# A change to a kernel

A Trainium2 kernel in raw Bass. Each change is traced through the code before it is run; then its result is given, and at the end why.

## The inputs

From the reference program:

~~~python
kernel_name = 'mk_gnn_resnorm_d4_gnn_r8_7cdd4b'
~~~

The reference program's inputs, by name, type and shape:

~~~text
x: float32 [6250, 256]
src: int32 [100000]
dst: int32 [100000]
edge_weight: float32 [100000]
node_vec: float32 [6250]
L0_gnn_weight: float32 [256, 256]
L0_gnn_b: float32 [256]
L1_gnn_gat_w: float32 [256, 256]
L1_gnn_gat_a_src: float32 [4, 64]
L1_gnn_gat_a_tgt: float32 [4, 64]
L1_gnn_gat_b: float32 [256]
L1_gnn_ln_local_g: float32 [256]
L1_gnn_ln_local_b: float32 [256]
L1_gnn_ln_global_g: float32 [256]
L1_gnn_ln_global_b: float32 [256]
L1_gnn_ln2_g: float32 [256]
L1_gnn_ln2_b: float32 [256]
L1_gnn_in_proj_w: float32 [512, 256]
L1_gnn_conv_w: float32 [256, 4]
L1_gnn_conv_b: float32 [256]
L1_gnn_x_proj_w: float32 [48, 256]
L1_gnn_dt_proj_w: float32 [256, 16]
L1_gnn_dt_proj_b: float32 [256]
L1_gnn_A_log: float32 [256, 16]
L1_gnn_D_param: float32 [256]
L1_gnn_out_proj_w: float32 [256, 256]
L1_gnn_wl: float32 [256, 256]
L1_gnn_wg: float32 [256, 256]
L1_gnn_ff1_w: float32 [512, 256]
L1_gnn_ff1_b: float32 [512]
L1_gnn_ff2_w: float32 [256, 512]
L1_gnn_ff2_b: float32 [256]
L2_gnn_W_left: float32 [512, 256]
L2_gnn_b_left: float32 [256]
L2_gnn_W_right: float32 [256, 256]
L3_gnn_W1: float32 [256, 256]
L3_gnn_a1_src: float32 [4, 64]
L3_gnn_a1_dst: float32 [4, 64]
L3_gnn_b1: float32 [256]
L3_gnn_ln_g: float32 [256]
L3_gnn_ln_b: float32 [256]
L3_gnn_W2: float32 [256, 256]
L3_gnn_a2_src: float32 [1, 256]
L3_gnn_a2_dst: float32 [1, 256]
L3_gnn_b2: float32 [256]
~~~

## The kernel

This version passes the check below. Parts that the changes do not touch are left out, as marked.

~~~python
from contextlib import ExitStack, contextmanager
import concourse.bass as bass
from concourse import mybir
F32 = mybir.dt.float32
I32 = mybir.dt.int32
U8 = mybir.dt.uint8
BF16 = mybir.dt.bfloat16
ALU = mybir.AluOpType
ACT = mybir.ActivationFunctionType
AX = mybir.AxisListType
ENG = mybir.EngineType
P = 128
N = 6250
E = 100000
D = 256
KD = D // P
T = -(-N // P)
# ... lines 18 to 25 left out
SB = 23
NS = EC // SB
HEADS = 4
HC = D // HEADS
EPS = 1e-5
# ... lines 31 to 36 left out
def wait_alone(eng, passed, sem, value):
    eng.wait_ge(sem, value)
    eng.sem_inc(passed, 1)
# ... lines 40 to 42 left out
        self.passed = self.sem("passed")
    def sem(self, name):
        s = self.nc.alloc_semaphore(f"{self.name}_{name}")
        self.sems.append(s)
        return s
    def sb(self, name, shape, dt=F32):
        return self.mem.enter_context(self.nc.sbuf_tensor(f"{self.name}_{name}", shape, dt))
# ... lines 50 to 60 left out
class Chain:
    def __init__(self, eng, sem, base=0):
        self.eng, self.sem, self.base, self.n = eng, sem, base, 0
    def __call__(self, ins):
        self.n += 1
        ins.then_inc(self.sem, 1)
        self.eng.wait_ge(self.sem, self.base + self.n)
def bc(ap, axis, n):
    shape = list(ap.shape)
    return ap.unsqueeze(axis).broadcast_to(shape[:axis] + [n] + shape[axis:])
def row_bc(dram, n=P):
    return dram.unsqueeze(0).broadcast_to([n, *dram.shape])
def constants(nc, c):
    with Stage(nc, "const") as st:
        made, cast = st.sem("made"), st.sem("cast")
# ... lines 76 to 97 left out
class Scatter:
    def __init__(self, st, e, row, listed, weighted=False):
# ... lines 100 to 102 left out
        self.copied, self.go, self.sent = st.sem("copied"), st.sem("go"), [st.sem(f"sent{k}") for k in range(2)]
    def batch(self, pool, k, it, first=False):
        cols = bass.ts(it * 2 + k, SB)
# ... lines 106 to 112 left out
        for to, src in parts:
# ... lines 114 to 130 left out
def place_edges(nc, c, src, dst, weight, e_dst, tiles_src, tiles_dst, by_src, by_dst):
    with Stage(nc, "place") as st:
# ... lines 133 to 156 left out
        chunked, ended, ge_set, placed, chain, iotas = (st.sem(x) for x in ("chunked", "ended", "ge_set", "placed", "chain", "iotas"))
# ... lines 158 to 253 left out
def tiles_of_batch(nc, e, engine, batch, lo=0, hi=B):
    return nc.values_load_multi_w_load_instructions(
        e.tile_row[0:1, bass.ds(batch * B + lo, hi - lo)], engines=[engine], min_val=0, max_val=T - 1)[1]
def load_edges(nc, name, listed, e):
    with Stage(nc, "load" + name) as st:
        raw = st.sb("raw", [P, CH + 1, LW])
        got, chain = st.sem("got"), st.sem("chain")
# ... lines 261 to 274 left out
def edge_pass(nc, c, name, e, table, acc, heads=0, weighted=False, edtab=None, top=None):
# ... lines 276 to 279 left out
    with Stage(nc, name) as st:
# ... lines 281 to 286 left out
        staged, go, gfree, oh_set = (st.sem(x) for x in ("staged", "go", "gfree", "oh_set"))
        msg_set, agg, added, chain, zeroed = (st.sem(x) for x in ("msg_set", "agg", "added", "chain", "zeroed"))
# ... lines 289 to 301 left out
        with nc.Block() as block:
            @block.scalar
            def _(act):
                def stage_index(k, batch):
                    act.activation(stage[:, k % DEEP, :], e.index[:, bass.ts(batch, B)], ACT.Copy).then_inc(staged, 1)
# ... lines 307 to 309 left out
                def evacuate(k, batch):
                    act.wait_ge(trans, batch + 1)
                    act.activation(ohT[:, k % 2, :, :], p_T[k % 2][:, :, :], ACT.Copy).then_inc(evac, 1)
# ... lines 313 to 347 left out
                def transposes(k, batch):
                    pe.wait_ge(cast, batch + 1)
                    for j in range(B):
                        last = pe.transpose(p_T[k % 2][:, j, :], ohb[:, k % 2, j, :], c.identb[:, :])
                    last.then_inc(trans, 1)
# ... lines 353 to 472 left out
G = 7
NG = T // G
assert NG * G == T
class Group:
    def __init__(self, nc, c, st):
        self.nc, self.c, self.st = nc, c, st
        self.pT = st.ps("pT", [P, G + 1, KD, P])
        self.pO = st.ps("pO", [P, G + 1, D])
        self.pS = self.pO[:, G, :].rearrange("p (g s) -> p g s", s=32)
        self.eps = st.sb("eps", [P, 1])
# ... lines 483 to 486 left out
    def stats(self, link, src, done):
        dve = link.eng
        for i in range(G):
            link.n += 1
            dve.bn_stats(self.s6[:, i, :], src[:, i, :]).then_inc(link.sem, 1)
        dve.wait_ge(link.sem, link.n)
        for i in range(G):
            last = dve.bn_aggr(self.mv[:, i, :], self.s6[:, i, :])
            if i < G - 1:
                link.n += 1
                last.then_inc(link.sem, 1)
        last.then_inc(done, 1)
# ... lines 499 to 514 stand in the diff
    def transposes(self, pe, src, done):
        for i in range(G):
            for k in range(KD):
                last = pe.transpose(self.pT[:, i, k, :], src[:, i, k * P:(k + 1) * P], self.c.ident[:, :])
        last.then_inc(done, 1)
    def evacuate(self, act, dst, done):
        act.activation(dst, self.pT[:, 0:G, :, :].rearrange("p g k n -> p k g n"), ACT.Copy).then_inc(done, 1)
    def product(self, pe, pairs, done):
        for i in range(G):
            for n, (xT, w) in enumerate(pairs):
                last = pe.matmul(self.pO[:, i, :], xT[:, i, :], w, start=n == 0, stop=n == len(pairs) - 1)
        if done is not None:
            last.then_inc(done, 1)
def halves_of(w):
    return w.rearrange("(k p) n -> p k n", p=P)
def attention_columns(nc, c, name, wT, a_src, a_dst, heads, wa):
    ch = D // heads
    with Stage(nc, name) as st:
# ... lines 533 to 535 left out
        zero, got, made = st.sem("zero"), st.sem("got"), st.sem("made")
# ... lines 537 to 567 left out
def bounds(nc, name, es, edtab, heads, with_self=None):
    with Stage(nc, name) as st:
        m, top = st.sb("m", [P, heads]), st.sb("top", [P, heads])
        z = st.sb("z", [P, T, heads])
        m_set, top_set, z_set, w_set, chain = (st.sem(x) for x in ("m_set", "top_set", "z_set", "w_set", "chain"))
        with nc.Block() as block:
            @block.vector
            def _(dve):
                link = Chain(dve, chain)
                dve.tensor_reduce(m[:, :], es[:, :, :].rearrange("p t h -> p h t"), AX.X, ALU.max).then_inc(m_set, 1)
# ... lines 578 to 580 left out
                if with_self is not None:
                    link(dve.tensor_tensor(z[:, :, :], es[:, :, :], edtab[:, :, 0:heads], ALU.add))
                    link(dve.scalar_tensor_tensor(z[:, :, :], z[:, :, :], 0.2, z[:, :, :], ALU.mult, ALU.max))
                    dve.tensor_tensor(z[:, :, :], z[:, :, :], edtab[:, :, heads:2 * heads], ALU.subtract).then_inc(z_set, 1)
            @block.gpsimd
            def _(pool):
                pool.wait_ge(m_set, 1)
                pool.partition_all_reduce(top[:, :], m[:, :], P, bass.bass_isa.ReduceOp.max).then_inc(top_set, 1)
# ... lines 589 to 593 left out
            if with_self is not None:
                @block.scalar
                def _(act):
                    act.wait_ge(z_set, 1)
                    act.activation(with_self[:, :, :], z[:, :, :], ACT.Exp).then_inc(w_set, 1)
class Projection:
    def __init__(self, grp, w, wa, heads, table, es, edtab):
        st, self.grp, self.heads, self.table, self.es, self.edtab = grp.st, grp, heads, table, es, edtab
        self.w, self.wa = w, wa
        self.row = st.sb("row", [P, G, D + heads])
        self.xT = st.sb("pxT", [P, KD, G, P])
        self.turned, self.moved, self.made, self.rowed, self.kept, self.stored, self.row_free = (
            st.sem("p_" + x) for x in ("turned", "moved", "made", "rowed", "kept", "stored", "row_free"))
    def tensor(self, pe, it, src, ready):
        pe.wait_ge(ready, it + 1)
        self.grp.transposes(pe, src, self.turned)
        pe.wait_ge(self.moved, it + 1)
        self.grp.product(pe, [(self.xT[:, k], self.w[:, k, :]) for k in range(KD)], None)
        for i in range(G):
            for k in range(KD):
# ... lines 614 to 619 stand in the diff
        self.grp.evacuate(act, self.xT[:, :, :, :], self.moved)
        act.wait_ge(self.made, it + 1)
        act.wait_ge(self.row_free, it + 1)
        act.activation(self.row[:, :, 0:D], self.grp.pO[:, 0:G, :], ACT.Copy).then_inc(self.rowed, 1)
        act.activation(self.row[:, :, D:], self.grp.pS[:, 0:G, 0:self.heads], ACT.Copy).then_inc(self.rowed, 1)
    def vector(self, dve, it):
        h = self.heads
        dve.wait_ge(self.rowed, it * 2 + 2)
        dve.tensor_copy(self.es[:, bass.ts(it, G), :], self.grp.pS[:, 0:G, 0:h]).then_inc(self.kept, 1)
        dve.tensor_copy(self.edtab[:, bass.ts(it, G), 0:h], self.grp.pS[:, 0:G, h:2 * h]).then_inc(self.kept, 1)
        dve.wait_ge(self.kept, it * 2 + 2)
    def sync(self, sp, it):
        wait_alone(sp, self.grp.st.passed, self.rowed, it * 2 + 2)
        sp.dma_start(self.table.rearrange("(t p) w -> p t w", p=P)[:, bass.ts(it, G), :], self.row[:, :, :]).then_inc(self.stored, 16)
        wait_alone(sp, self.row_free, self.stored, it * 16 + 16)
def tiles_of(dram):
    return dram.rearrange("(t p) w -> p t w", p=P)
def layer0_nodes(nc, c, x, acc, xr, w0, b0, gat_wT, wa, table, es, edtab, noise, keyed, rank_i, seq):
    with Stage(nc, "node0") as st:
        grp = Group(nc, c, st)
        w_sb, wp_sb, b_sb = st.sb("w", [P, KD, D]), st.sb("wp", [P, KD, D]), st.sb("b", [P, D])
# ... lines 641 to 644 left out
        proj = Projection(grp, wp_sb, wa, HEADS, table, es, edtab)
        weights, x_got, rows_set, turned, moved, made, chain = (
            st.sem(x) for x in ("weights", "x_got", "rows_set", "turned", "moved", "made", "chain"))
        var, rooted, y_set, eps_set, kept = (st.sem(x) for x in ("var", "rooted", "y_set", "eps_set", "kept"))
        got, key_set, key_kept, back, ranks, rank_set, sent = (
            st.sem(x) for x in ("got", "key_set", "key_kept", "back", "ranks", "rank_set", "sent"))
        with nc.Block() as block:
            @block.sync
            def _(sp):
                sp.dma_start(key[:, :], noise).then_inc(got, 16)
                sp.dma_start(w_sb[:, :, :], halves_of(w0)).then_inc(weights, 16)
                sp.dma_start(wp_sb[:, :, :], halves_of(gat_wT)).then_inc(weights, 16)
                sp.dma_start(b_sb[:, :], row_bc(b0)).then_inc(weights, 16)
                sp.wait_ge(key_set, 1)
                sp.dma_start(keyed.rearrange("(p t) -> p t", t=T), key[:, :]).then_inc(key_kept, 16)
                sp.sem_inc(proj.row_free, 1)
                sp.dma_start(x_in[:, :, :], tiles_of(x)[:, 0:G, :]).then_inc(x_got, 16)
# ... lines 662 to 664 left out
                with sp.Fori(1, NG) as it:
                    wait_alone(sp, st.passed, kept, it)
                    sp.dma_start(x_in[:, :, :], tiles_of(x)[:, bass.ts(it, G), :]).then_inc(x_got, 16)
                    proj.sync(sp, it)
            @block.gpsimd
            def _(pool):
                pool.wait_ge(rank_set, 1)
                for t in range(T):
                    pool.indirect_dma_start(out=seq, out_offset=bass.IndirectOffsetOnAxis(ap=rank_i[:, t:t + 1], axis=0),
                                            in_=xr[:, t, :], in_offset=None).then_inc(sent, 16)
                pool.wait_ge(sent, 16 * T)
            @block.scalar
            def _(act):
                act.wait_ge(eps_set, 1)
                with act.Fori(0, NG) as it:
                    act.activation(rows[:, :, :], acc[:, bass.ts(it, G), 0:D], ACT.Copy).then_inc(rows_set, 1)
                    act.wait_ge(turned, it + 1)
                    grp.evacuate(act, aT[:, :, :, :], moved)
                    grp.root(act, it + 1, var, rooted)
                    proj.scalar(act, it)
            @block.tensor
            def _(pe):
                pe.wait_ge(weights, 48)
                with pe.Fori(0, NG) as it:
                    pe.wait_ge(rows_set, it + 1)
                    grp.transposes(pe, rows, turned)
# ... lines 691 to 696 stand in the diff
                jk = junk[:, :].rearrange("q (t p) -> q t p", t=T)
                order = Chain(dve, ranks)
                def rank_tile(t):
                    order(dve.tensor_scalar(jk[:, t:T, :], by[:, t:T, :], key[:, t:t + 1], 0.0, ALU.is_lt, ALU.add,
                                            accum_out=less[:, t:t + 1]))
                    order(dve.scalar_tensor_tensor(junk2[:, :], by[:, t, :], key[:, t:t + 1], c.before[:, :],
                                                   ALU.is_equal, ALU.mult, accum_out=tied[:, t:t + 1]))
                    if t:
# ... lines 705 to 709 left out
                dve.memset(grp.eps[:, :], EPS).then_inc(eps_set, 1)
                order(dve.memset(upto[:, :], 0.0))
                dve.wait_ge(got, 16)
                dve.tensor_tensor(key[:, :], key[:, :], acc[:, :, D], ALU.add).then_inc(key_set, 1)
                dve.wait_ge(key_set, 1)
                dve.wait_ge(weights, 48)
                link = Chain(dve, chain)
                for g in range(NG):
                    dve.wait_ge(x_got, g * 16 + 16)
                    dve.wait_ge(made, g + 1)
# ... lines 720 to 723 left out
                    dve.sem_inc(y_set, 1)
                    link(dve.tensor_copy(xr[:, bass.ts(g, G), :], y[:, :, :]))
                    dve.sem_inc(kept, 1)
# ... lines 727 to 738 left out
        self.sem, self.names = sem, names.split()
    def after(self, chunk, name):
        return chunk * len(self.names) + (self.names.index(name) + 1)
def mamba(nc, c, seq, w, out, e_dst, by_dst):
# ... lines 743 to 745 left out
    with Stage(nc, "mamba") as st:
# ... lines 747 to 768 left out
        (wts, setup, r_got, turned, projected, bc_made, dt_made, spread, dA_set, y_made, o_made, o_set, o_kept, out_free) = (
            st.sem(x) for x in ("wts", "setup", "r_got", "turned", "projected", "bc_made", "dt_made", "spread", "dA_set",
                                "y_made", "o_made", "o_set", "o_kept", "out_free"))
# ... lines 772 to 788 left out
        with nc.Block() as block:
            @block.sync
            def _(sp):
# ... lines 792 to 799 left out
                def load(i):
                    wait_alone(sp, st.passed, turned, i)
                    sp.dma_start(rows[:, :, :], chunk(seq, i)).then_inc(r_got, 16)
                def store(i):
                    wait_alone(sp, st.passed, o_set, i * 2 + 2)
                    sp.dma_start(chunk(out, i), y_out[:, :, :]).then_inc(o_kept, 16)
                    wait_alone(sp, out_free, o_kept, i * 16 + 16)
# ... lines 807 to 834 left out
                def transposes(j):
                    pe.wait_ge(r_got, j * 16 + 16)
                    for k in range(KD):
                        for s in range(SUB):
                            last = pe.transpose(pW[k][:, s * TR:(s + 1) * TR], rows[:, s, k * P:(k + 1) * P], ident[0:TR, 0:TR])
                    last.then_inc(turned, 1)
# ... lines 841 to 1127 left out
def denominators(nc, name, acc, edtab, heads, rden, top=None, w_self=None):
    with Stage(nc, name) as st:
        m = st.sb("m", [P, 1])
        z = st.sb("z", [P, T, heads])
        m_set, z_set, g_set, chain = (st.sem(x) for x in ("m_set", "z_set", "g_set", "chain"))
        with nc.Block() as block:
            if top is not None:
                @block.gpsimd
                def _(pool):
                    pool.partition_all_reduce(m[:, :], top[:, :], P, bass.bass_isa.ReduceOp.max).then_inc(m_set, 1)
                @block.scalar
                def _(act):
                    act.wait_ge(z_set, 1)
                    act.activation(z[:, :, :], z[:, :, :], ACT.Exp).then_inc(g_set, 1)
            @block.vector
            def _(dve):
                link = Chain(dve, chain)
                if top is not None:
                    dve.wait_ge(m_set, 1)
# ... lines 1147 to 1151 left out
                    link(dve.reciprocal(rden[:, :, :], z[:, :, :]))
                elif w_self is not None:
                    link(dve.tensor_tensor(z[:, :, :], acc[:, :, D:D + heads], w_self[:, :, :], ALU.add))
                    link(dve.tensor_scalar(z[:, :, :], z[:, :, :], 1e-37, None, ALU.max))
                    link(dve.reciprocal(rden[:, :, :], z[:, :, :]))
                else:
                    link(dve.tensor_scalar(z[:, :, :], acc[:, :, D:D + heads], 1.0, None, ALU.max))
                    link(dve.reciprocal(rden[:, :, :], z[:, :, :]))
def layer1_nodes(nc, c, acc, xr, rden, rank_i, y_seq, w, table):
    with Stage(nc, "node1") as st:
        grp = Group(nc, c, st)
        FF = 2 * D
        MF = FF // P
        wl, wg = st.sb("wl", [P, KD, D]), st.sb("wg", [P, KD, D])
        f1, f2, f1b = st.sb("f1", [P, KD, FF]), st.sb("f2", [P, MF, D]), st.sb("f1b", [P, MF])
# ... lines 1167 to 1183 stand in the diff
                for dst, src in ((wl[:, :, :], halves_of(w["wlT"])), (wg[:, :, :], halves_of(w["wgT"])),
                                 (f1[:, :, :], halves_of(w["ff1_wT"])), (f2[:, :, :], w["ff2_wT"].rearrange("(k p) n -> p k n", p=P))):
                    sp.dma_start(dst, src).then_inc(weights, 16)
# ... lines 1187 to 1197 stand in the diff
                    pool.wait_ge(staged, it + 1)
                    pool.sem_inc(go, 1)
                    for i in range(G):
                        pool.indirect_dma_start(out=yg[:, i, :], out_offset=None, in_=y_seq,
# ... lines 1202 to 1302 stand in the diff
            "weights", "summed", "x_set", "m_set", "turned", "moved", "made", "chain", "var", "rooted", "y_set"))
        with nc.Block() as block:
            @block.sync
            def _(sp):
                sp.dma_start(wl[:, :, :], halves_of(w_left)).then_inc(weights, 16)
                sp.dma_start(wr[:, :, :], halves_of(w_right)).then_inc(weights, 16)
                sp.dma_start(wp[:, :, :], halves_of(w1)).then_inc(weights, 16)
                sp.dma_start(b_sb[:, :], row_bc(b_left)).then_inc(weights, 16)
                sp.sem_inc(proj.row_free, 1)
                with sp.Fori(0, NG) as it:
# ... lines 1313 to 1357 stand in the diff
        wp = st.sb("wp", [P, KD, D])
        v = [st.sb(f"v{i}", [P, D]) for i in range(3)]
        hin, s, y = st.sb("hin", [P, G, D + HEADS]), st.sb("s", [P, G, D]), st.sb("y", [P, G, D])
        proj = Projection(grp, wp, wa, 1, table, es, edtab)
        weights, h_got, chain, var, rooted, y_set, used = (st.sem(x) for x in ("weights", "h_got", "chain", "var", "rooted", "y_set", "used"))
        with nc.Block() as block:
            @block.sync
            def _(sp):
                sp.dma_start(wp[:, :, :], halves_of(w2)).then_inc(weights, 16)
# ... lines 1367 to 1411 stand in the diff
        b_sb = st.sb("b", [P, D])
        hin, s, y = st.sb("hin", [P, G, D + 1]), st.sb("s", [P, G, D]), st.sb("y", [P, G, D])
        weights, h_got, chain, var, rooted, y_set, used, kept, y_free = (
            st.sem(x) for x in ("weights", "h_got", "chain", "var", "rooted", "y_set", "used", "kept", "y_free"))
        with nc.Block() as block:
            @block.sync
# ... lines 1418 to 1429 stand in the diff
                with act.Fori(0, NG) as it:
                    grp.root(act, it + 1, var, rooted)
            @block.vector
# ... lines 1433 to 1439 stand in the diff
                    dve.wait_ge(h_got, it * 16 + 16)
                    own_edge(dve, link, it, s, hin, acc, w_self, rden, 1)
                    dve.sem_inc(used, 1)
                    link(dve.tensor_tensor(s[:, :, :], s[:, :, :], bc(b_sb[:, :], 1, G), ALU.add))
# ... lines 1444 to 1451 stand in the diff
        self.ones, self.iota_i, self.iota, self.ident = sb("ones"), sb("iota_i", I32), sb("iota"), sb("ident")
        self.before, self.after, self.upto = sb("before"), sb("after"), sb("upto")
        self.identb = sb("identb", BF16)
def program(nc, a, out):
    dram = lambda name, shape: nc.dram_tensor(name, shape, F32).ap()
    by_src, by_dst = dram("by_src", (P * (CH + 1), LW)), dram("by_dst", (P * (CH + 1), LW))
    tab1, tab2, tab3, tab4 = (dram(n, (NP, w)) for n, w in (("tab1", D + HEADS), ("tab2", D), ("tab3", D + HEADS), ("tab4", D + 1)))
    keyed, seq, y_seq = dram("keyed", (NP,)), dram("seq", (NP, D)), dram("y_seq", (NP, D))
    l1 = {n[7:]: v for n, v in a.items() if n.startswith("L1_gnn_")}
    with ExitStack() as mem:
        sb = lambda n, s, dt=F32: mem.enter_context(nc.sbuf_tensor(n, s, dt))
        c = Constants(nc, mem)
        constants(nc, c)
        wa1, wa3, wa4 = sb("wa1", [P, KD, 2 * HEADS]), sb("wa3", [P, KD, 2 * HEADS]), sb("wa4", [P, KD, 2])
        attention_columns(nc, c, "att1", a["L1_gnn_gat_w"], a["L1_gnn_gat_a_src"], a["L1_gnn_gat_a_tgt"], HEADS, wa1)
# ... lines 1467 to 1469 left out
        es, edtab, rden, w_self = sb("es", [P, T, HEADS]), sb("edtab", [P, T, 2 * HEADS]), sb("rden", [P, T, HEADS]), sb("w_self", [P, T, HEADS])
        es4, edtab4, rden4, w_self4 = sb("es4", [P, T, 1]), sb("edtab4", [P, T, 2]), sb("rden4", [P, T, 1]), sb("w_self4", [P, T, 1])
        rank_i = sb("rank_i", [P, T], I32)
        tiles_src, tiles_dst = sb("tiles_src", [1, CX], I32), sb("tiles_dst", [1, CX], I32)
        e = Edges(nc, mem, "e")
        place_edges(nc, c, a["src"], a["dst"], a["edge_weight"], e, tiles_src, tiles_dst, by_src, by_dst)
        xr = sb("xr", [P, T, D])
        acc_shape = [P, T, D + HEADS]
        with nc.sbuf_tensor("acc0", acc_shape, F32) as acc:
# ... lines 1479 to 1487 left out
        acc = sb("acc", acc_shape)
# ... lines 1489 to 1537 left out
~~~

## The check

Each version is built for the chip and then run in the instruction-level simulator with its race detector on. The run must end, and the outputs must be finite and agree with the reference within bounds. A version can fail by a data race, a semaphore race, a deadlock, NaN or inf, wrong values, a read of memory that it has not written, or a refusal by the build. The simulator fills memory that was never written with NaN and refuses most reads of bytes that still belong to an earlier tile.

## Change 1, to the kernel above

~~~diff
--- before.py
+++ after.py
@@ -499,16 +499,17 @@
     def root(self, act, n, done, rooted):
         act.wait_ge(done, n)
         act.activation(self.dev[:, :], self.mv[:, :, 1], ACT.Sqrt, bias=self.eps[:, 0:1]).then_inc(rooted, 1)
-    def scale(self, link, n, dst, src, done, rooted, gain=None, shift=None):
+    def scale(self, link, n, dst, src, done, rooted, gain=None, shift=None, each=None):
         dve = link.eng
         dve.wait_ge(done, n)
         dve.wait_ge(rooted, n)
         link(dve.reciprocal(self.rstd[:, :], self.dev[:, :]))
         for i in range(G):
-            link.n += 1
+            link.n += not each
             dve.tensor_scalar(dst[:, i, :], src[:, i, :], self.mv[:, i, 0:1], self.rstd[:, i:i + 1],
-                              ALU.subtract, ALU.mult).then_inc(link.sem, 1)
-        dve.wait_ge(link.sem, link.n)
+                              ALU.subtract, ALU.mult).then_inc(each or link.sem, 1)
+        if not each:
+            dve.wait_ge(link.sem, link.n)
         if gain is not None:
             link(dve.tensor_tensor(dst, dst, bc(gain[:, :], 1, G), ALU.mult))
             link(dve.tensor_tensor(dst, dst, bc(shift[:, :], 1, G), ALU.add))
@@ -614,6 +615,7 @@
                 last = pe.matmul(self.grp.pS[:, i, 0:2 * self.heads], self.xT[:, k, i, :], self.wa[:, k, :],
                                  start=k == 0, stop=k == KD - 1)
         last.then_inc(self.made, 1)
+    def wait_taken(self, pe, it):
         pe.wait_ge(self.kept, it * 2 + 2)
     def scalar(self, act, it):
         act.wait_ge(self.turned, it + 1)
@@ -691,6 +693,7 @@
                     pe.wait_ge(moved, it + 1)
                     grp.product(pe, [(aT[:, k], w_sb[:, k, :]) for k in range(KD)], made)
                     proj.tensor(pe, it, y, y_set)
+                    proj.wait_taken(pe, it)
             @block.vector
             def _(dve):
                 by = keys[:, :].rearrange("q (p t) -> q t p", t=T)
@@ -1167,17 +1170,19 @@
         names = ("gat_b", "ln_local_g", "ln_local_b", "ln_global_g", "ln_global_b", "ff2_b", "ln2_g", "ln2_b")
         v = {n: st.sb(n, [P, D]) for n in names}
         ridx = st.sb("ridx", [P, G], I32)
-        yg = st.sb("yg", [P, G, D])
-        a, hl, x1 = st.sb("a", [P, G, D]), st.sb("hl", [P, G, D]), st.sb("x1", [P, G, D])
-        lT = st.sb("lT", [P, KD, G, P])
-        gT = st.sb("gT", [P, KD, G, P])
-        rT = st.sb("rT", [P, MF, G, P])
-        (weights, staged, go, y_got, chain, neg, pos_, var, rooted, hl_set, hg_set, turned, moved, gated, e_gate, h_set,
-         f_made, f_set, ff_made, out_set, kept, a_free) = (st.sem(x) for x in (
+        a, hl, yg, gate, h = (st.sb(x, [P, G, D]) for x in ("a", "hl", "yg", "gate", "h"))
+        lT, gT, rT = st.sb("lT", [P, KD, G, P]), st.sb("gT", [P, KD, G, P]), st.sb("rT", [P, MF, G, P])
+        (weights, staged, go, y_got, chain, neg, pos_, var, rooted, hl_set, hg_set, turned, moved, gated, gate_set, h_set,
+         f_made, f_set, ff_made, ff_taken, out_set, kept) = (st.sem(x) for x in (
              "weights", "staged", "go", "y_got", "chain", "neg", "pos", "var", "rooted", "hl_set", "hg_set", "turned",
-             "moved", "gated", "e_gate", "h_set", "f_made", "f_set", "ff_made", "out_set", "kept", "a_free"))
+             "moved", "gated", "gate_set", "h_set", "f_made", "f_set", "ff_made", "ff_taken", "out_set", "kept"))
         def hidden(m):
             return grp.pT[:, :, :, :].rearrange("p (u g) k n -> p u (g k) n", u=2)[:, m % 2, 0:G, :]
+        def pipeline(engine, begin, end):
+            begin(0)
+            with engine.Fori(0, NG - 1) as it:
+                end(it, lambda: begin(it + 1))
+            end(NG - 1, None)
         with nc.Block() as block:
             @block.sync
             def _(sp):
@@ -1187,11 +1192,10 @@
                 sp.dma_start(f1b[:, :], w["ff1_b"].rearrange("(k p) -> p k", p=P), allow_slow_non_contiguous=True).then_inc(weights, 16)
                 for n in names:
                     sp.dma_start(v[n][:, :], row_bc(w[n])).then_inc(weights, 16)
-                sp.sem_inc(a_free, 1)
                 with sp.Fori(0, NG) as it:
-                    wait_alone(sp, st.passed, out_set, it + 2)
-                    sp.dma_start(tiles_of(table)[:, bass.ts(it, G), :], a[:, :, :]).then_inc(kept, 16)
-                    wait_alone(sp, a_free, kept, it * 16 + 16)
+                    wait_alone(sp, st.passed, out_set, it * G + G)
+                    sp.dma_start(tiles_of(table)[:, bass.ts(it, G), :], xr[:, bass.ts(it, G), :]).then_inc(kept, 16)
+                sp.wait_ge(kept, 16 * NG)
             @block.gpsimd
             def _(pool):
                 with pool.Fori(0, NG) as it:
@@ -1202,101 +1206,133 @@
                                                 in_offset=bass.IndirectOffsetOnAxis(ap=ridx[:, i:i + 1], axis=0)).then_inc(y_got, 16)
             @block.scalar
             def _(act):
+                def stage_index(i):
+                    act.activation(ridx[:, :], rank_i[:, bass.ts(i, G)], ACT.Copy).then_inc(staged, 1)
+                def feed(i, m):
+                    act.wait_ge(f_made, i * MF + (m + 1))
+                    act.activation(rT[:, m, :, :], hidden(m), ACT.Relu, bias=f1b[:, m:m + 1]).then_inc(f_set, 1)
+                def exponential(i):
+                    act.wait_ge(neg, i + 1)
+                    act.activation(hl[:, :, :], hl[:, :, :], ACT.Exp).then_inc(pos_, 1)
+                def begin(i, between=None):
+                    for s, dst in enumerate((lT, gT)):
+                        act.wait_ge(turned, i * 3 + (s + 1))
+                        grp.evacuate(act, dst[:, :, :, :], moved)
+                    if between:
+                        between()
+                    act.wait_ge(gated, i + 1)
+                    act.activation(gate[:, :, :], grp.pO[:, 0:G, :], ACT.Sigmoid).then_inc(gate_set, 1)
+                def end(i, more):
+                    act.wait_ge(h_set, i + 1)
+                    if more:
+                        stage_index(i + 1)
+                    act.wait_ge(turned, i * 3 + 3)
+                    grp.evacuate(act, lT[:, :, :, :], moved)
+                    feed(i, 0)
+                    if more:
+                        exponential(i + 1)
+                    for m in range(1, MF):
+                        feed(i, m)
+                    if more:
+                        for s in range(2):
+                            grp.root(act, i * 4 + (3 + s), var, rooted)
+                        begin(i + 1, between=lambda: grp.root(act, i * 4 + 5, var, rooted))
+                        grp.root(act, i * 4 + 6, var, rooted)
+                    else:
+                        for s in range(2):
+                            grp.root(act, i * 4 + (3 + s), var, rooted)
                 act.wait_ge(weights, 16 * 13 + 1)
-                with act.Fori(0, NG) as it:
-                    act.wait_ge(out_set, it + 1)
-                    act.activation(ridx[:, :], rank_i[:, bass.ts(it, G)], ACT.Copy).then_inc(staged, 1)
-                    act.wait_ge(neg, it + 1)
-                    act.activation(hl[:, :, :], hl[:, :, :], ACT.Exp).then_inc(pos_, 1)
-                    grp.root(act, it * 4 + 1, var, rooted)
-                    act.wait_ge(turned, it * 3 + 1)
-                    grp.evacuate(act, lT[:, :, :, :], moved)
-                    grp.root(act, it * 4 + 2, var, rooted)
-                    act.wait_ge(turned, it * 3 + 2)
-                    grp.evacuate(act, gT[:, :, :, :], moved)
-                    act.wait_ge(gated, it + 1)
-                    act.activation(a[:, :, :], grp.pO[:, 0:G, :], ACT.Exp, scale=-1.0).then_inc(e_gate, 1)
-                    act.wait_ge(turned, it * 3 + 3)
-                    grp.evacuate(act, lT[:, :, :, :], moved)
-                    for m in range(MF):
-                        act.wait_ge(f_made, it * MF + (m + 1))
-                        act.activation(rT[:, m, :, :], hidden(m), ACT.Relu, bias=f1b[:, m:m + 1]).then_inc(f_set, 1)
-                    grp.root(act, it * 4 + 3, var, rooted)
-                    grp.root(act, it * 4 + 4, var, rooted)
+                stage_index(0)
+                exponential(0)
+                for s in range(2):
+                    grp.root(act, 1 + s, var, rooted)
+                begin(0)
+                with act.Fori(0, NG - 1) as it:
+                    end(it, True)
+                end(NG - 1, False)
             @block.tensor
             def _(pe):
-                pe.wait_ge(weights, 16 * 13 + 1)
-                with pe.Fori(0, NG) as it:
-                    pe.wait_ge(hl_set, it + 1)
+                def begin(i):
+                    pe.wait_ge(hl_set, i + 1)
                     grp.transposes(pe, hl, turned)
-                    pe.wait_ge(hg_set, it + 1)
-                    pe.wait_ge(moved, it * 3 + 1)
+                    pe.wait_ge(hg_set, i + 1)
+                    pe.wait_ge(moved, i * 3 + 1)
                     grp.transposes(pe, yg, turned)
-                    pe.wait_ge(moved, it * 3 + 2)
+                    pe.wait_ge(moved, i * 3 + 2)
+                    pe.wait_ge(ff_taken, i + 1)
                     grp.product(pe, [(lT[:, k], wl[:, k, :]) for k in range(KD)] + [(gT[:, k], wg[:, k, :]) for k in range(KD)], gated)
-                    pe.wait_ge(h_set, it + 1)
-                    grp.transposes(pe, hl, turned)
-                    pe.wait_ge(moved, it * 3 + 3)
+                def end(i, more):
+                    pe.wait_ge(h_set, i + 1)
+                    grp.transposes(pe, h, turned)
+                    pe.wait_ge(moved, i * 3 + 3)
                     for m in range(MF):
                         if m >= 2:
-                            pe.wait_ge(f_set, it * MF + (m - 1))
+                            pe.wait_ge(f_set, i * MF + (m - 1))
                         out = hidden(m)
                         for lo, hi in ((0, 4), (4, G)):
                             for k in range(KD):
                                 last = pe.matmul(out[:, lo:hi, :], f1[:, k, m * P:(m + 1) * P], lT[:, k, lo:hi, :], start=k == 0, stop=k == KD - 1)
                         last.then_inc(f_made, 1)
-                    pe.wait_ge(f_set, it * MF + MF)
+                    pe.wait_ge(f_set, i * MF + MF)
                     grp.product(pe, [(rT[:, m], f2[:, m, :]) for m in range(MF)], ff_made)
+                    if more:
+                        more()
+                pe.wait_ge(weights, 16 * 13 + 1)
+                pipeline(pe, begin, end)
             @block.vector
             def _(dve):
+                def begin(link, i, first):
+                    link(dve.tensor_tensor(a[:, :, :].rearrange("p g (h c) -> p g h c", h=HEADS),
+                                           acc[:, bass.ts(i, G), 0:D].rearrange("p g (h c) -> p g h c", h=HEADS),
+                                           bc(rden[:, bass.ts(i, G), :], 3, HC), ALU.mult))
+                    link(dve.tensor_tensor(a[:, :, :], a[:, :, :], xr[:, bass.ts(i, G), :], ALU.add))
+                    link(dve.tensor_tensor(a[:, :, :], a[:, :, :], bc(v["gat_b"][:, :], 1, G), ALU.add))
+                    dve.tensor_scalar(hl[:, :, :], a[:, :, :], 0.0, None, ALU.min).then_inc(neg, 1)
+                    dve.wait_ge(neg, i + 1)
+                    link(dve.tensor_scalar(a[:, :, :], a[:, :, :], 0.0, -1.0, ALU.max, ALU.add))
+                    dve.wait_ge(pos_, i + 1)
+                    link(dve.tensor_tensor(a[:, :, :], a[:, :, :], hl[:, :, :], ALU.add))
+                    grp.stats(link, a, var)
+                    grp.scale(link, first, hl[:, :, :], a, var, rooted, v["ln_local_g"], v["ln_local_b"])
+                    dve.sem_inc(hl_set, 1)
+                    dve.wait_ge(y_got, i * (16 * G) + 16 * G)
+                    link(dve.tensor_tensor(yg[:, :, :], yg[:, :, :], xr[:, bass.ts(i, G), :], ALU.add))
+                    grp.stats(link, yg, var)
+                    grp.scale(link, first + 1, yg[:, :, :], yg, var, rooted, v["ln_global_g"], v["ln_global_b"])
+                    dve.sem_inc(hg_set, 1)
+                def end(link, i, more):
+                    dve.wait_ge(moved, i * 3 + 2)
+                    link(dve.tensor_tensor(hl[:, :, :], hl[:, :, :], yg[:, :, :], ALU.subtract))
+                    dve.wait_ge(gate_set, i + 1)
+                    link(dve.tensor_tensor(hl[:, :, :], hl[:, :, :], gate[:, :, :], ALU.mult))
+                    link(dve.tensor_tensor(h[:, :, :], hl[:, :, :], yg[:, :, :], ALU.add))
+                    dve.sem_inc(h_set, 1)
+                    if more:
+                        begin(link, i + 1, i * 4 + 3)
+                    norm = i * 4 + (5 if more else 3)
+                    dve.wait_ge(ff_made, i + 1)
+                    link(dve.tensor_tensor(h[:, :, :], h[:, :, :], grp.pO[:, 0:G, :], ALU.add))
+                    dve.sem_inc(ff_taken, 1)
+                    link(dve.tensor_tensor(h[:, :, :], h[:, :, :], bc(v["ff2_b"][:, :], 1, G), ALU.add))
+                    grp.stats(link, h, var)
+                    grp.scale(link, norm, h[:, :, :], h, var, rooted, v["ln2_g"], v["ln2_b"])
+                    link(dve.tensor_tensor(h[:, :, :], h[:, :, :], xr[:, bass.ts(i, G), :], ALU.add))
+                    grp.stats(link, h, var)
+                    grp.scale(link, norm + 1, xr[:, bass.ts(i, G), :], h, var, rooted, each=out_set)
                 dve.memset(grp.eps[:, :], EPS).then_inc(weights, 1)
                 dve.wait_ge(weights, 16 * 13 + 1)
-                dve.sem_inc(out_set, 1)
-                with dve.Fori(0, NG) as it:
+                dve.sem_inc(ff_taken, 1)
+                begin(Chain(dve, chain), 0, 1)
+                with dve.Fori(0, NG - 1) as it:
                     dve.sem_clear(chain)
-                    link = Chain(dve, chain)
-                    link(dve.tensor_copy(x1[:, :, :], xr[:, bass.ts(it, G), :]))
-                    dve.wait_ge(a_free, it + 1)
-                    for h in range(HEADS):
-                        link(dve.tensor_tensor(a[:, :, h * HC:(h + 1) * HC], acc[:, bass.ts(it, G), h * HC:(h + 1) * HC],
-                                               bc(rden[:, bass.ts(it, G), h], 2, HC), ALU.mult))
-                    link(dve.tensor_tensor(a[:, :, :], a[:, :, :], x1[:, :, :], ALU.add))
-                    link(dve.tensor_tensor(a[:, :, :], a[:, :, :], bc(v["gat_b"][:, :], 1, G), ALU.add))
-                    dve.tensor_scalar(hl[:, :, :], a[:, :, :], 0.0, None, ALU.min).then_inc(neg, 1)
-                    dve.wait_ge(pos_, it + 1)
-                    link(dve.tensor_scalar(a[:, :, :], a[:, :, :], 0.0, -1.0, ALU.max, ALU.add))
-                    link(dve.tensor_tensor(a[:, :, :], a[:, :, :], hl[:, :, :], ALU.add))
-                    grp.stats(link, a, var)
-                    grp.scale(link, it * 4 + 1, hl[:, :, :], a, var, rooted, v["ln_local_g"], v["ln_local_b"])
-                    dve.sem_inc(hl_set, 1)
-                    dve.wait_ge(y_got, it * (16 * G) + 16 * G)
-                    link(dve.tensor_tensor(yg[:, :, :], yg[:, :, :], x1[:, :, :], ALU.add))
-                    grp.stats(link, yg, var)
-                    grp.scale(link, it * 4 + 2, yg[:, :, :], yg, var, rooted, v["ln_global_g"], v["ln_global_b"])
-                    dve.sem_inc(hg_set, 1)
-                    dve.wait_ge(moved, it * 3 + 2)
-                    link(dve.tensor_tensor(hl[:, :, :], hl[:, :, :], yg[:, :, :], ALU.subtract))
-                    dve.wait_ge(e_gate, it + 1)
-                    link(dve.tensor_scalar(a[:, :, :], a[:, :, :], 1.0, None, ALU.add))
-                    link(dve.reciprocal(a[:, :, :], a[:, :, :]))
-                    link(dve.tensor_tensor(hl[:, :, :], hl[:, :, :], a[:, :, :], ALU.mult))
-                    link(dve.tensor_tensor(hl[:, :, :], hl[:, :, :], yg[:, :, :], ALU.add))
-                    dve.sem_inc(h_set, 1)
-                    dve.wait_ge(ff_made, it + 1)
-                    link(dve.tensor_tensor(a[:, :, :], hl[:, :, :], grp.pO[:, 0:G, :], ALU.add))
-                    link(dve.tensor_tensor(a[:, :, :], a[:, :, :], bc(v["ff2_b"][:, :], 1, G), ALU.add))
-                    grp.stats(link, a, var)
-                    grp.scale(link, it * 4 + 3, a[:, :, :], a, var, rooted, v["ln2_g"], v["ln2_b"])
-                    link(dve.tensor_tensor(x1[:, :, :], x1[:, :, :], a[:, :, :], ALU.add))
-                    grp.stats(link, x1, var)
-                    grp.scale(link, it * 4 + 4, a[:, :, :], x1, var, rooted)
-                    link(dve.tensor_copy(xr[:, bass.ts(it, G), :], a[:, :, :]))
-                    dve.sem_inc(out_set, 1)
+                    end(Chain(dve, chain), it, True)
+                dve.sem_clear(chain)
+                end(Chain(dve, chain), NG - 1, False)
 def layer2_nodes(nc, c, acc, xr, rcnt, w_left, w_right, b_left, w1, wa, table, es, edtab):
     with Stage(nc, "node2") as st:
         grp = Group(nc, c, st)
         wl, wr, wp, b_sb = st.sb("wl", [P, 2 * KD, D]), st.sb("wr", [P, KD, D]), st.sb("wp", [P, KD, D]), st.sb("b", [P, D])
-        xin, mean = st.sb("xin", [P, G, D]), st.sb("mean", [P, G, D])
+        xin, mean, s, y = (st.sb(x, [P, G, D]) for x in ("xin", "mean", "s", "y"))
         xT, mT = st.sb("xT", [P, KD, G, P]), st.sb("mT", [P, KD, G, P])
         proj = Projection(grp, wp, wa, HEADS, table, es, edtab)
         (weights, summed, x_set, m_set, turned, moved, made, chain, var, rooted, y_set) = (st.sem(x) for x in (
@@ -1313,45 +1349,67 @@
                     proj.sync(sp, it)
             @block.scalar
             def _(act):
+                def turn(i):
+                    for t, dst in ((1, xT), (2, mT)):
+                        act.wait_ge(turned, i * 2 + t)
+                        grp.evacuate(act, dst[:, :, :, :], moved)
+                def end(i):
+                    grp.root(act, i + 1, var, rooted)
+                    proj.scalar(act, i)
                 act.wait_ge(weights, 16 * 4 + 1)
-                with act.Fori(0, NG) as it:
-                    for t, dst in ((1, xT), (2, mT)):
-                        act.wait_ge(turned, it * 2 + t)
-                        grp.evacuate(act, dst[:, :, :, :], moved)
-                    grp.root(act, it + 1, var, rooted)
-                    proj.scalar(act, it)
+                turn(0)
+                with act.Fori(0, NG - 1) as it:
+                    turn(it + 1)
+                    end(it)
+                end(NG - 1)
             @block.tensor
             def _(pe):
+                def turn(i):
+                    pe.wait_ge(x_set, i + 1)
+                    grp.transposes(pe, xin, turned)
+                    pe.wait_ge(m_set, i + 1)
+                    pe.wait_ge(moved, i * 2 + 1)
+                    grp.transposes(pe, mean, turned)
+                def sage(i):
+                    pe.wait_ge(moved, i * 2 + 2)
+                    grp.product(pe, [(xT[:, k], wl[:, k, :]) for k in range(KD)] + [(mT[:, k], wl[:, KD + k, :]) for k in range(KD)], made)
                 pe.wait_ge(summed, 1)
-                with pe.Fori(0, NG) as it:
-                    pe.wait_ge(x_set, it + 1)
-                    grp.transposes(pe, xin, turned)
-                    pe.wait_ge(m_set, it + 1)
-                    pe.wait_ge(moved, it * 2 + 1)
-                    grp.transposes(pe, mean, turned)
-                    pe.wait_ge(moved, it * 2 + 2)
-                    grp.product(pe, [(xT[:, k], wl[:, k, :]) for k in range(KD)] + [(mT[:, k], wl[:, KD + k, :]) for k in range(KD)], made)
-                    proj.tensor(pe, it, mean, y_set)
+                turn(0)
+                sage(0)
+                with pe.Fori(0, NG - 1) as it:
+                    turn(it + 1)
+                    pe.wait_ge(moved, it * 2 + 4)
+                    proj.tensor(pe, it, y, y_set)
+                    proj.wait_taken(pe, it)
+                    sage(it + 1)
+                proj.tensor(pe, NG - 1, y, y_set)
             @block.vector
             def _(dve):
+                def load(i):
+                    dve.tensor_copy(xin[:, :, :], xr[:, bass.ts(i, G), :]).then_inc(x_set, 1)
+                    dve.tensor_tensor(mean[:, :, :], acc[:, bass.ts(i, G), 0:D], bc(rcnt[:, bass.ts(i, G), 0], 2, D),
+                                      ALU.mult).then_inc(m_set, 1)
+                def norm(link, i):
+                    dve.wait_ge(made, i + 1)
+                    link(dve.tensor_tensor(s[:, :, :], xr[:, bass.ts(i, G), :], grp.pO[:, 0:G, :], ALU.add))
+                    link(dve.tensor_tensor(s[:, :, :], s[:, :, :], bc(b_sb[:, :], 1, G), ALU.add))
+                    grp.stats(link, s, var)
+                    grp.scale(link, i + 1, y[:, :, :], s, var, rooted)
+                    dve.sem_inc(y_set, 1)
+                    link(dve.tensor_copy(xr[:, bass.ts(i, G), :], y[:, :, :]))
                 dve.memset(grp.eps[:, :], EPS).then_inc(weights, 1)
                 dve.wait_ge(weights, 16 * 4 + 1)
                 dve.tensor_tensor(wl[:, 0:KD, :], wl[:, 0:KD, :], wr[:, :, :], ALU.add).then_inc(summed, 1)
-                with dve.Fori(0, NG) as it:
+                load(0)
+                with dve.Fori(0, NG - 1) as it:
                     dve.sem_clear(chain)
-                    link = Chain(dve, chain)
-                    dve.tensor_copy(xin[:, :, :], xr[:, bass.ts(it, G), :]).then_inc(x_set, 1)
-                    dve.tensor_tensor(mean[:, :, :], acc[:, bass.ts(it, G), 0:D], bc(rcnt[:, bass.ts(it, G), 0], 2, D),
-                                      ALU.mult).then_inc(m_set, 1)
-                    dve.wait_ge(x_set, it + 1)
-                    dve.wait_ge(made, it + 1)
-                    link(dve.tensor_tensor(xin[:, :, :], xin[:, :, :], grp.pO[:, 0:G, :], ALU.add))
-                    link(dve.tensor_tensor(xin[:, :, :], xin[:, :, :], bc(b_sb[:, :], 1, G), ALU.add))
-                    grp.stats(link, xin, var)
-                    grp.scale(link, it + 1, mean[:, :, :], xin, var, rooted)
-                    dve.sem_inc(y_set, 1)
-                    link(dve.tensor_copy(xr[:, bass.ts(it, G), :], mean[:, :, :]))
+                    dve.wait_ge(moved, it * 2 + 2)
+                    load(it + 1)
+                    norm(Chain(dve, chain), it)
                     proj.vector(dve, it)
+                dve.sem_clear(chain)
+                norm(Chain(dve, chain), NG - 1)
+                proj.vector(dve, NG - 1)
 def layer3_middle(nc, c, acc, rden, w_self, tab_in, b1, ln_g, ln_b, w2, wa, table, es, edtab):
     with Stage(nc, "node3") as st:
         grp = Group(nc, c, st)
@@ -1367,45 +1425,55 @@
                 for dst, src in zip(v, (b1, ln_g, ln_b)):
                     sp.dma_start(dst[:, :], row_bc(src)).then_inc(weights, 16)
                 sp.sem_inc(proj.row_free, 1)
-                with sp.Fori(0, NG) as it:
+                sp.dma_start(hin[:, :, :], tiles_of(tab_in)[:, 0:G, :]).then_inc(h_got, 16)
+                with sp.Fori(0, NG - 1) as it:
                     wait_alone(sp, st.passed, used, it + 1)
-                    sp.dma_start(hin[:, :, :], tiles_of(tab_in)[:, bass.ts(it, G), :]).then_inc(h_got, 16)
+                    sp.dma_start(hin[:, :, :], tiles_of(tab_in)[:, bass.ts(it + 1, G), :]).then_inc(h_got, 16)
                     proj.sync(sp, it)
+                proj.sync(sp, NG - 1)
             @block.scalar
             def _(act):
                 act.wait_ge(weights, 65)
-                with act.Fori(0, NG) as it:
+                grp.root(act, 1, var, rooted)
+                with act.Fori(1, NG) as it:
+                    proj.scalar(act, it - 1)
                     grp.root(act, it + 1, var, rooted)
-                    proj.scalar(act, it)
+                proj.scalar(act, NG - 1)
             @block.tensor
             def _(pe):
                 pe.wait_ge(weights, 65)
-                with pe.Fori(0, NG) as it:
+                proj.tensor(pe, 0, y, y_set)
+                with pe.Fori(1, NG) as it:
+                    pe.wait_ge(y_set, it + 1)
+                    proj.wait_taken(pe, it - 1)
                     proj.tensor(pe, it, y, y_set)
             @block.vector
             def _(dve):
-                dve.memset(grp.eps[:, :], EPS).then_inc(weights, 1)
-                dve.wait_ge(weights, 65)
-                dve.sem_inc(used, 1)
-                with dve.Fori(0, NG) as it:
-                    dve.sem_clear(chain)
-                    link = Chain(dve, chain)
+                def group(link, it, first=False):
                     dve.wait_ge(h_got, it * 16 + 16)
                     own_edge(dve, link, it, s, hin, acc, w_self, rden, HEADS)
                     dve.sem_inc(used, 1)
                     link(dve.tensor_tensor(s[:, :, :], s[:, :, :], bc(v[0][:, :], 1, G), ALU.add))
                     grp.stats(link, s, var)
+                    if not first:
+                        proj.vector(dve, it - 1)
                     grp.scale(link, it + 1, y[:, :, :], s, var, rooted, v[1], v[2])
                     link(dve.tensor_scalar(y[:, :, :], y[:, :, :], 0.0, None, ALU.max))
                     dve.sem_inc(y_set, 1)
-                    proj.vector(dve, it)
+                dve.memset(grp.eps[:, :], EPS).then_inc(weights, 1)
+                dve.wait_ge(weights, 65)
+                group(Chain(dve, chain), 0, first=True)
+                with dve.Fori(1, NG) as it:
+                    dve.sem_clear(chain)
+                    group(Chain(dve, chain), it)
+                proj.vector(dve, NG - 1)
 def own_edge(dve, link, it, s, hin, acc, w_self, rden, heads):
-    ch = D // heads
-    for h in range(heads):
-        cols = slice(h * ch, (h + 1) * ch)
-        link(dve.tensor_tensor(s[:, :, cols], hin[:, :, cols], bc(w_self[:, bass.ts(it, G), h], 2, ch), ALU.mult))
-        link(dve.tensor_tensor(s[:, :, cols], s[:, :, cols], acc[:, bass.ts(it, G), cols], ALU.add))
-        link(dve.tensor_tensor(s[:, :, cols], s[:, :, cols], bc(rden[:, bass.ts(it, G), h], 2, ch), ALU.mult))
+    by_head = lambda ap: ap.rearrange("p g (h c) -> p g h c", h=heads)
+    each = lambda per_node: bc(per_node[:, bass.ts(it, G), 0:heads], 3, D // heads)
+    out = by_head(s[:, :, :])
+    link(dve.tensor_tensor(out, by_head(hin[:, :, 0:D]), each(w_self), ALU.mult))
+    link(dve.tensor_tensor(s[:, :, :], s[:, :, :], acc[:, bass.ts(it, G), 0:D], ALU.add))
+    link(dve.tensor_tensor(out, out, each(rden), ALU.mult))
 def layer3_end(nc, c, acc, rden, w_self, tab_in, xr, b2, out):
     with Stage(nc, "node4") as st:
         grp = Group(nc, c, st)
@@ -1418,12 +1486,16 @@
             def _(sp):
                 sp.dma_start(b_sb[:, :], row_bc(b2)).then_inc(weights, 16)
                 sp.sem_inc(y_free, 1)
-                with sp.Fori(0, NG) as it:
+                def store(i):
+                    wait_alone(sp, st.passed, y_set, i * G + G)
+                    sp.dma_start(tiles_of(out)[:, bass.ts(i, G), :], y[:, :, :]).then_inc(kept, 16)
+                    wait_alone(sp, y_free, kept, i * 16 + 16)
+                sp.dma_start(hin[:, :, :], tiles_of(tab_in)[:, 0:G, :]).then_inc(h_got, 16)
+                with sp.Fori(0, NG - 1) as it:
                     wait_alone(sp, st.passed, used, it + 1)
-                    sp.dma_start(hin[:, :, :], tiles_of(tab_in)[:, bass.ts(it, G), :]).then_inc(h_got, 16)
-                    wait_alone(sp, st.passed, y_set, it + 1)
-                    sp.dma_start(tiles_of(out)[:, bass.ts(it, G), :], y[:, :, :]).then_inc(kept, 16)
-                    wait_alone(sp, y_free, kept, it * 16 + 16)
+                    sp.dma_start(hin[:, :, :], tiles_of(tab_in)[:, bass.ts(it + 1, G), :]).then_inc(h_got, 16)
+                    store(it)
+                store(NG - 1)
             @block.scalar
             def _(act):
                 act.wait_ge(weights, 17)
@@ -1433,7 +1505,6 @@
             def _(dve):
                 dve.memset(grp.eps[:, :], EPS).then_inc(weights, 1)
                 dve.wait_ge(weights, 17)
-                dve.sem_inc(used, 1)
                 with dve.Fori(0, NG) as it:
                     dve.sem_clear(chain)
                     link = Chain(dve, chain)
@@ -1444,8 +1515,8 @@
                     link(dve.tensor_tensor(s[:, :, :], s[:, :, :], xr[:, bass.ts(it, G), :], ALU.add))
                     grp.stats(link, s, var)
                     dve.wait_ge(y_free, it + 1)
-                    grp.scale(link, it + 1, y[:, :, :], s, var, rooted)
-                    dve.sem_inc(y_set, 1)
+                    grp.scale(link, it + 1, y[:, :, :], s, var, rooted, each=y_set)
+                    dve.wait_ge(y_set, it * G + G)
 class Constants:
     def __init__(self, nc, mem):
         sb = lambda n, dt=F32: mem.enter_context(nc.sbuf_tensor(n, [P, P], dt))
~~~

### Trace

1. Hunks in order.
- `scale` gains `each`: the G `tensor_scalar` increments go to another semaphore and the closing wait is skipped.
- `Projection.tensor` ends at `made`. Its `kept` wait becomes `wait_taken`.
- Node0's PE calls `wait_taken` right after `tensor`.
- Node1 tiles: `x1` goes, `gate` and `h` come; semaphores `gate_set` and `ff_taken` replace `e_gate` and `a_free`.
- Node1 SP stores `xr` slices straight to `table`.
- Node1 ACT, PE and DVE are software pipelined (group i+1 begins inside the end of i); the gate uses Sigmoid.
- Node2 adds `s`, `y`; `turn(i+1)` precedes the projection of i.
- Node3 prefetches `hin` and delays `proj.vector`.
- `own_edge` handles all heads with 4-D views.
- Node4 prefetches `hin` and stores on `y_set` counts of G.

2. `scale`. With `each=None`, `link.n += not each` adds 1 and `each or link.sem` is the chain, as before. With a semaphore, `link.n` is unchanged and the chain gets nothing. The preceding `link(dve.reciprocal(...))` waits for the full chain count, including the seven `bn_stats` and six `bn_aggr` increments, so a following `sem_clear(chain)` has nothing outstanding.

3. Node0: `wait_taken` directly follows `proj.tensor`, so the instruction stream is identical.

4. Node1 constants: NG = 49/7 = 7, MF = 4. `weights` gets 5+8 = 13 DMAs plus the memset, matching `16 * 13 + 1`. `ff_taken` starts at 1. pT is 8*2*128*4 = 8192 B, four banks; pO is another four. `hidden(m)` takes two banks by m%2, each matmul inside one bank (4 or 3 blocks of 128).

5. Norm numbering. DVE: `begin(...,0,1)` uses 1,2. `end(0)`: begin(1) uses 3,4, then norm 5,6. `end(1)`: 7,8 then 9,10. `end(6,False)`: norm = 27,28, after 2+4*6 = 26 earlier. ACT: 1,2; then i*4+3, +4, +5 (between), +6; last 27,28. Both orders agree. `mv` and `dev` are reused only after `rooted` n and after the reciprocal's wait.

6. Does the first trip deadlock? ACT stages the index, then does exp at `neg` 1 and roots 1,2. DVE reaches `var` 2 needing only `pos_` 1, `rooted` 1 and `y_got` 112, which the pool gives after `staged` 1. PE transposes hl at `hl_set` 1, needs `moved` 1, then `moved` 2 and `ff_taken` 1. ACT `begin(0)` evacuates twice, waits `gated` 1 and writes gate. DVE `end(0)` passes `moved` 2 and `gate_set` 1 and gives `h_set` 1.
Next DVE needs `pos_` 2. ACT's exp(1) sits after `feed(0,0)`, which needs `turned` 3, `moved` 3 and `f_made` 1; PE and ACT supply these without DVE. Feeds 1 to 3 let PE reach `ff_made` 1. Roots 3,4 serve begin(1). ACT begin(1) takes `turned` 4,5, then root 5; DVE passes `ff_made` 1, gives `ff_taken` 2 and then `var` 5. PE's product passes, `gated` 2 arrives, then gate and root 6. No cycle. The middle trip i=3 repeats this with `moved` 9+2 and 9+3, `f_made` 13 to 16. The last trip has no next group, and ACT's roots follow the feeds.

7. Node1 PSUM. `begin(i+1)` transposes into pT after PE waited `f_set` i*4+4, so every `hidden` read is over. pO: the FF product follows `h_set`, which follows `gate_set`; the next gate product waits `ff_taken` i+2, incremented after DVE's chained pO read. No two engines share a pO bank unordered.

8. Node1 SBUF reuse.
- `yg`: gather i+1 needs `staged`, which ACT gives after `h_set` i+1; DVE had by then read yg, and `moved` i*3+2 covers PE. The same wait covers `ridx`, since DVE held the full `y_got`.
- `hl`: `min` for i+1 follows the chained `h` write, and PE's transposes are covered by `moved`. `a` is rewritten after the added `dve.wait_ge(neg, i + 1)`.
- `lT`: overwritten in `end` after `gated`, and in `begin(i+1)` after all `f_made`. `rT` is rewritten after f_made of the next group, later on PE than the product. MATMULs complete in program order.
- `gate`: rewritten after `gated` i+2, whose `hl_set` and `hg_set` postdate DVE's read.
- `h`: rewritten in end(i+1), after `ff_made` i+1.

9. Suspicion: the last `scale` of node1 leaves seven `tensor_scalar`s unwaited on DVE, reading `h`, `mv`, `rstd`; does end(i+1) overwrite `h` too early? Two chained DVE operations (subtract, multiply) complete first. The Trainium skill's PSUM page calls the VectorE queue strict FIFO. In the running code ACT's `root` reads all seven groups' variances in `mv` after waiting only for `var`, which only the last `bn_aggr` raises, so a later DVE completion already stands for earlier ones. `mv` and `rstd` are rewritten later still.

10. The `xr` store: SP waits `out_set` it*7+7, all seven tiles of that slice. Later DVE trips touch other `xr` slices. The in-flight stores share `kept`, but the only wait is the total 112, so no partial mixture satisfies it.

11. Node2. DVE `load(it+1)` waits `moved` it*2+2, so xin and mean are transposed already. PE `turn(it+1)` uses pT after `moved` it*2+2 and the earlier projection's `moved`; `moved` it*2+4 comes before the projection's transposes. xT is overwritten by ACT after `turned` it*2+3, which PE raises after `sage(it)`. pO is read by `norm`, then by ACT and DVE; `sage(it+1)` follows `wait_taken(it)`, i.e. `kept` it*2+2. `norm` writes only the `xr` slice it, and load read the next one. ACT turn(1) needs only load(1), so no cycle. Final `turned` is 14.

12. Node3. PE trip 1 waits `y_set` 2, then `kept` 2. DVE group 1 does `proj.vector(0)` after its stats and before it overwrites y; `rowed` 2 implies PE's y transposes are done. ACT does scalar(0), then root 2. SP loads hin(1) at `used` 1, stores row 0, gives `row_free` 2. The last trip's `proj.vector(6)` meets scalar(6). All close.

13. `own_edge`: views are p, g, h, c: three free dims, matching the 3-D tensor_tensor patterns. heads=4: 4*64; heads=1: 1*256. `w_self` and `rden` broadcast over c only, which is the same arithmetic. Node1's GAT product has the same form.

14. Node4: SP prefetches hin(it+1) at `used` it+1, and stores at `y_set` it*7+7; DVE waits `y_free` it+1 before writing y and then the same `y_set` value. Last values 49 and `y_free` 7 agree.

15. Space. Node1 gains one [P,7,256] tile, 7168 B, to about 85 KB for the stage; `xr` and `acc` add 101,136 B, and the printed constants and node tables about 9 KB: roughly 196 KB in total. `Edges`, `tiles_src` and `tiles_dst` have sizes in lines left out, so the total cannot be formed. This stays an open risk against roughly 208 KiB.

16. Values: Sigmoid of the product equals the old 1/(1+exp(-x)); (h-g)*gate+g is unchanged; residuals read `xr` before it is overwritten.

17. Weighing: no printed line yields a race, cycle or unwritten read. The riskiest new access is DVE's rewrite of `h` after unwaited `tensor_scalar`s, closed by the chained subtract and multiply ahead of it. The remaining doubt is SBUF space in node1. The forecast is a pass.

Verdict before the run: it passes the check (chance of passing: 80 in 100).

### Result

The version passed the check.

## Why change 1 passed

A near version failed with a data race:

~~~text
RaceCondition: Single-core race (core 0)
WRITE(node4_s) without proper synchronization with prior op READ(node4_s) which is DVE instruction #10904, but this WRITE is only synchronized with DVE instructions through #10899.
[cut]
~~~

From that version to this one:

~~~diff
--- before.py
+++ after.py
@@ -1517,4 +1517,5 @@
                     dve.wait_ge(y_free, it + 1)
                     grp.scale(link, it + 1, y[:, :, :], s, var, rooted, each=y_set)
+                    dve.wait_ge(y_set, it * G + G)
 class Constants:
     def __init__(self, nc, mem):
~~~

`scale` called with `each=y_set` skips its closing wait `dve.wait_ge(link.sem, link.n)` and sends the seven `tensor_scalar` increments to `y_set`. In node4 those instructions read `s`. The next trip's first DVE compute instruction is the `link(dve.tensor_tensor(out, by_head(hin[:, :, 0:D]), each(w_self), ALU.mult))` of `own_edge`, which writes `s`. Before it, DVE waits only on `h_got`, whose increments come from a load and say nothing about those reads. `dve.wait_ge(y_set, it * G + G)` makes DVE wait for all seven.

The near version lacks exactly that line. Its message names a WRITE of `node4_s` against the READ in DVE instruction #10904, with DVE synchronised only through #10899, likely the chained reciprocal. The writer is likely that first `own_edge` product. Before change 1, `scale` itself waited on the chain in node4.

Node1 also skips the wait, with `each=out_set`. There `end` runs a chained subtract and multiply before it rewrites `h`, so a later DVE completion has been awaited.

The deciding rule, from the message and the code: issue order on DVE does not order a write after an earlier read; a wait on that read, or on a later DVE compute instruction, does. The Trainium skill's Vector engine page says its DRAIN is no data-visibility fence, though it measures only read-after-write. This overwrite was not run on a chip.

The trace in hindsight. The forecast was right. Step 9 decided it: it asked what orders the unwaited `tensor_scalar` reads in node1 and closed it with the chained subtract and multiply. Step 14 mentioned the node4 wait ("then the same `y_set` value") but never said that it guards `s` from the next trip's `own_edge`. That is the place where the near version broke, so the riskiest line was seen without its purpose. Step 15 rested on left-out sizes of `Edges`, `tiles_src` and `tiles_dst`; the pass settles that the build found space.

To carry over. When a helper's closing wait is dropped because its increments go to another semaphore, check every caller in a loop: the first same-engine write to the tile it read needs a wait that covers those reads, such as one on them or on a later compute instruction of that engine, or an explicit drain.
